# A change to a kernel

A Trainium2 kernel in raw Bass. Each change is traced through the code before it is run; then its result is given, and at the end why.

## The inputs

From the reference program:

~~~python
kernel_name = 'mk_dlrm_tower_d1_rec_r8_7601f8'
~~~

The reference program's inputs, by name, type and shape:

~~~text
dense_ctx: float32 [1024, 16]
ids: int32 [1024, 39]
tbl_0: float32 [12500, 16]
tbl_1: float32 [12500, 16]
tbl_2: float32 [125000, 16]
tbl_3: float32 [125000, 16]
tbl_4: float32 [125000, 16]
tbl_5: float32 [1000, 16]
tbl_6: float32 [1250, 16]
tbl_7: float32 [12500, 16]
tbl_8: float32 [1000, 16]
tbl_9: float32 [125000, 16]
tbl_10: float32 [1250, 16]
tbl_11: float32 [12500, 16]
tbl_12: float32 [1250, 16]
tbl_13: float32 [12500, 16]
tbl_14: float32 [125000, 16]
tbl_15: float32 [12500, 16]
tbl_16: float32 [125000, 16]
tbl_17: float32 [1000, 16]
tbl_18: float32 [125000, 16]
tbl_19: float32 [1250, 16]
tbl_20: float32 [125000, 16]
tbl_21: float32 [1000, 16]
tbl_22: float32 [12500, 16]
tbl_23: float32 [125000, 16]
tbl_24: float32 [12500, 16]
tbl_25: float32 [1000, 16]
tbl_26: float32 [12500, 16]
tbl_27: float32 [1000, 16]
tbl_28: float32 [1250, 16]
tbl_29: float32 [12500, 16]
tbl_30: float32 [12500, 16]
tbl_31: float32 [1000, 16]
tbl_32: float32 [1250, 16]
tbl_33: float32 [1250, 16]
tbl_34: float32 [125000, 16]
tbl_35: float32 [1250, 16]
tbl_36: float32 [125000, 16]
tbl_37: float32 [1250, 16]
tbl_38: float32 [125000, 16]
W_top1: float32 [208, 512]
b_top1: float32 [512]
W_top2: float32 [512, 256]
b_top2: float32 [256]
W_top3: float32 [256, 1]
L0_rec_W0: float32 [1521, 128]
L0_rec_W1: float32 [2496, 128]
~~~

## The kernel

This version passes the check below.

~~~python
from contextlib import ExitStack
import numpy as np
import concourse.bass as bass
from concourse import mybir
FIELDS, DIM, BATCH = 39, 16, 1024
HALF, WIDE = 64, 128
DENSE, TOP1, TOP2 = 16, 512, 256
P = 128
U = 512
S = U // DIM
UNITS = BATCH // S
RU = 4
ROUNDS = UNITS // RU
RS = RU * S
FB, FG = P // S, 10
CYC = 3
PAIR0 = FIELDS * CYC
NEAR, FAR = 4, 3
TILES0 = NEAR + FAR
HOP = 20
ROWS = FIELDS + HOP + CYC - 1
STORED = FB * FG
GI, SI = 8, 5
GJ, TJ = 16, 4
SPLIT = (2, 3, 2, 3)
PLAIN = tuple(SI - n for n in SPLIT)
SMAX, PMAX = max(SPLIT), max(PLAIN)
NSPLIT, NPLAIN = sum(SPLIT), sum(PLAIN)
S_AT = [sum(SPLIT[:t]) for t in range(TJ)]
P_AT = [sum(PLAIN[:t]) for t in range(TJ)]
ZS_BUFS, ZP_BUFS, HI_BUFS, LO_BUFS = 2, 3, 3, 3
DIRECT_DENSE = HALF + DENSE
M1, M2 = TOP1 // P, TOP2 // P
GROUPS = M1 + M2 + 1
def tower(nc, table, ids, id_base, w0_ij, w0_ji, w1_split, w1_plain, dense_t, w_top1, b_top1, w_top2, b_top2,
          w_top3, out):
    f32, f32r, i32 = mybir.dt.float32, mybir.dt.float32r, mybir.dt.int32
    ALU, ACT, AX = mybir.AluOpType, mybir.ActivationFunctionType, mybir.AxisListType
    x_dram = nc.dram_tensor("x_dram", (UNITS, ROWS, U), f32, kind="Internal").ap()
    h_dram = nc.dram_tensor("h_dram", (UNITS, HALF, U), f32, kind="Internal").ap()
    X_UNIT, H_UNIT = ROWS * U, HALF * U
    with ExitStack() as ctx:
        def sb(name, shape, dtype=f32):
            return ctx.enter_context(nc.sbuf_tensor(name, shape, dtype))
        def ps(name, shape):
            return ctx.enter_context(nc.psum_tensor(name, shape, f32))
        def sem(name):
            return ctx.enter_context(nc.semaphore(name))
        w0_sb = sb("w0_sb", [PAIR0, TILES0, WIDE])
        w1_sb = sb("w1_sb", [P, NPLAIN, WIDE])
        w1_hi = sb("w1_hi", [P, NSPLIT, WIDE], f32r)
        w1_lo = sb("w1_lo", [P, NSPLIT, WIDE], f32r)
        wt1_sb = sb("wt1_sb", [P, 2, TOP1])
        wt2_sb = sb("wt2_sb", [P, M1, TOP2])
        wt3_sb = sb("wt3_sb", [P, M2])
        bt1_sb = sb("bt1_sb", [P, M1])
        bt2_sb = sb("bt2_sb", [P, M2])
        ids_sb = sb("ids_sb", [P, UNITS * FG], i32)
        base_sb = sb("base_sb", [P, FG], i32)
        emb = [sb(f"emb{q}", [P, FG, DIM]) for q in range(RU)]
        own = sb("own", [PAIR0, U])
        hop = sb("hop", [PAIR0, U])
        near = sb("near", [PAIR0, NEAR, U])
        feat_rep = [sb(f"feat_rep{k}", [P, SI, U]) for k in range(2)]
        hid_rep = [sb(f"hid_rep{k}", [P, TJ, U]) for k in range(2)]
        z0 = sb("z0", [PAIR0, TILES0, U])
        zp = [sb(f"zp{k}", [P, PMAX, U]) for k in range(ZP_BUFS)]
        zs = [sb(f"zs{k}", [P, SMAX, U]) for k in range(ZS_BUFS)]
        z_hi = [sb(f"z_hi{k}", [P, SMAX, U], f32r) for k in range(HI_BUFS)]
        z_lo = [sb(f"z_lo{k}", [P, SMAX, U], f32r) for k in range(LO_BUFS)]
        act0 = [sb(f"act0_{k}", [P, U]) for k in range(2)]
        act1 = [sb(f"act1_{k}", [P, U]) for k in range(2)]
        low = sb("low", [P, BATCH])
        top0 = low[0:DIRECT_DENSE, :]
        y_sb = low[96:97, :]
        top1 = sb("top1", [P, BATCH])
        h1 = sb("h1", [P, M1, RS])
        h2 = sb("h2", [P, M2, RS])
        w0_back = z0[:, :, 0:WIDE]
        w1_whole = feat_rep[1][:].rearrange("p s u -> p (s u)")[:, 0:NSPLIT * WIDE].rearrange("p (n l) -> p n l", l=WIDE)
        cur0 = [ps(f"cur0_{k}", [P, U]) for k in range(2)]
        cur1 = [ps(f"cur1_{k}", [P, U]) for k in range(2)]
        hid_ps = [ps(f"hid_ps{k}", [P, U]) for k in range(2)]
        top_ps = ps("top_ps", [P, M1, RS])
        out_ps = ps("out_ps", [P, M1, RS])
        ids_in = sem("ids_in")
        rows_made = sem("rows_made")
        w0_in = sem("w0_in")
        w1_in = sem("w1_in")
        mlp_in = sem("mlp_in")
        w0_folded = sem("w0_folded")
        w1_rounded = sem("w1_rounded")
        w1_parted = sem("w1_parted")
        gathered = [sem(f"gathered{q}") for q in range(RU)]
        x_stored = [sem(f"x_stored{q}") for q in range(RU)]
        x_wrapped = [sem(f"x_wrapped{k}") for k in range(2)]
        pair_in = sem("pair_in")
        hop_in = sem("hop_in")
        feat_in = [sem(f"feat_in{k}") for k in range(2)]
        hid_in = [sem(f"hid_in{k}") for k in range(2)]
        hid_moved = sem("hid_moved")
        z0_made = sem("z0_made")
        zp_made = sem("zp_made")
        zs_made = sem("zs_made")
        hi_made = sem("hi_made")
        lo_made = sem("lo_made")
        cur0_done = sem("cur0_done")
        zp_used = sem("zp_used")
        split_used = sem("split_used")
        act0_done = sem("act0_done")
        act1_done = sem("act1_done")
        h_stored = [sem(f"h_stored{k}") for k in range(2)]
        sum0_done = sem("sum0_done")
        sum1_done = sem("sum1_done")
        mlp_mm = sem("mlp_mm")
        mlp_act = sem("mlp_act")
        y_stored = sem("y_stored")
        block = ctx.enter_context(nc.Block())
        @block.gpsimd
        def _(pool):
            pool.wait_ge(rows_made, 1)
            for u in range(UNITS):
                q = u % RU
                if u >= RU:
                    pool.wait_ge(x_stored[q], 16 * FB * (u // RU))
                for g in range(FG):
                    nc.gpsimd.indirect_dma_start(
                        emb[q][:, g, :], None, table,
                        bass.IndirectOffsetOnAxis(ids_sb[:, u * FG + g:u * FG + g + 1], 0)).then_inc(gathered[q], 16)
        @block.sync
        def _(sp):
            sp.dma_start(ids_sb[:], ids).then_inc(ids_in, 16)
            sp.dma_start(base_sb[:], id_base).then_inc(ids_in, 16)
            sp.dma_start(w0_sb[:], w0_ij).then_inc(w0_in, 16)
            sp.dma_start(w0_back, w0_ji).then_inc(w0_in, 16)
            sp.dma_start(w1_whole, w1_split).then_inc(w1_in, 16)
            sp.dma_start(w1_sb[:], w1_plain).then_inc(w1_in, 16)
            def store_x(u):
                q = u % RU
                sp.wait_ge(gathered[q], 16 * FG * (u // RU + 1))
                for fb in range(FB):
                    sp.dma_start(bass.AP(x_dram.tensor, u * X_UNIT + FG * fb * U, [[DIM, S], [U, FG], [1, DIM]]),
                                 emb[q][fb * S:(fb + 1) * S, :, :]).then_inc(x_stored[q], 16)
            def wrap_x(u):
                sp.wait_ge(x_stored[u % RU], 16 * FB * (u // RU + 1))
                sp.dma_start(bass.AP(x_dram.tensor, u * X_UNIT + STORED * U, [[U, ROWS - STORED], [1, U]]),
                             bass.AP(x_dram.tensor, u * X_UNIT + (STORED - FIELDS) * U, [[U, ROWS - STORED], [1, U]])
                             ).then_inc(x_wrapped[u % 2], 16)
            def load_pair(u):
                if u:
                    sp.wait_ge(z0_made, 2 * u)
                sp.wait_ge(x_wrapped[u % 2], 16 * (u // 2 + 1))
                sp.dma_start(own[:], bass.AP(x_dram.tensor, u * X_UNIT, [
                    [U, FIELDS], [0, CYC], [1, U]])).then_inc(pair_in, 16)
                sp.dma_start(near[:], bass.AP(x_dram.tensor, u * X_UNIT, [
                    [U, FIELDS], [NEAR * U, CYC], [1, NEAR * U]])).then_inc(pair_in, 16)
                sp.dma_start(hop[:], bass.AP(x_dram.tensor, u * X_UNIT + HOP * U, [
                    [U, FIELDS], [U, CYC], [1, U]])).then_inc(hop_in, 16)
            def load_feat(u):
                if u == 1:
                    sp.wait_ge(w1_parted, 1)
                if u >= 2:
                    sp.wait_ge(zp_made, TJ * (u - 1))
                sp.dma_start(feat_rep[u % 2][:], bass.AP(x_dram.tensor, u * X_UNIT, [
                    [0, GJ], [SI * U, GI], [1, SI * U]])).then_inc(feat_in[u % 2], 16)
            def store_hidden(u):
                sp.wait_ge(act0_done, u + 1)
                sp.dma_start(bass.AP(h_dram.tensor, u * H_UNIT, [[U, HALF], [1, U]]),
                             act0[u % 2][HALF:, :]).then_inc(h_stored[u % 2], 16)
            def load_hidden(u):
                if u >= 2:
                    sp.wait_ge(hid_moved, TJ * (u - 1))
                sp.wait_ge(h_stored[u % 2], 16 * (u // 2 + 1))
                sp.dma_start(hid_rep[u % 2][:], bass.AP(h_dram.tensor, u * H_UNIT, [
                    [TJ * U, GJ], [0, GI], [1, TJ * U]])).then_inc(hid_in[u % 2], 16)
            store_x(0)
            wrap_x(0)
            load_pair(0)
            load_feat(0)
            store_x(1)
            wrap_x(1)
            load_pair(1)
            store_hidden(0)
            load_hidden(0)
            store_x(2)
            wrap_x(2)
            load_pair(2)
            store_hidden(1)
            sp.dma_start(wt1_sb[0:HALF, 0, :], w_top1[0:HALF, :]).then_inc(mlp_in, 16)
            sp.dma_start(wt1_sb[:, 1, :], w_top1[HALF:HALF + P, :]).then_inc(mlp_in, 16)
            sp.dma_start(wt1_sb[HALF:DIRECT_DENSE, 0, :], w_top1[HALF + P:, :]).then_inc(mlp_in, 16)
            sp.dma_start(wt2_sb[:], w_top2.rearrange("(k p) m -> p k m", p=P)).then_inc(mlp_in, 16)
            sp.dma_start(wt3_sb[:], w_top3).then_inc(mlp_in, 16)
            sp.dma_start(bt1_sb[:], b_top1).then_inc(mlp_in, 16)
            sp.dma_start(bt2_sb[:], b_top2).then_inc(mlp_in, 16)
            sp.dma_start(top0[HALF:DIRECT_DENSE, :], dense_t).then_inc(mlp_in, 16)
            store_x(3)
            wrap_x(3)
            for u in range(UNITS):
                if u + 1 < UNITS:
                    load_feat(u + 1)
                    load_hidden(u + 1)
                if u + 3 < UNITS:
                    load_pair(u + 3)
                if u + 4 < UNITS:
                    store_x(u + 4)
                if u + 2 < UNITS:
                    store_hidden(u + 2)
                if u + 4 < UNITS:
                    wrap_x(u + 4)
            sp.wait_ge(mlp_act, GROUPS * ROUNDS)
            sp.dma_start(out.rearrange("b o -> o b"), y_sb[:]).then_inc(y_stored, 16)
            sp.wait_ge(y_stored, 16)
        @block.scalar
        def _(act):
            act.wait_ge(w1_in, 32)
            nc.scalar.activation(w1_hi[:], w1_whole, ACT.Copy).then_inc(w1_rounded, 1)
            def relu0(u):
                act.wait_ge(cur0_done, u + 1)
                if u >= 2:
                    act.wait_ge(h_stored[u % 2], 16 * (u // 2))
                    act.wait_ge(sum0_done, u - 1)
                nc.scalar.activation(act0[u % 2][:], cur0[u % 2][:], ACT.Relu).then_inc(act0_done, 1)
            def relu1(u):
                act.wait_ge(split_used, TJ * (u + 1))
                if u >= 2:
                    act.wait_ge(sum1_done, u - 1)
                nc.scalar.activation(act1[u % 2][:], cur1[u % 2][:], ACT.Relu).then_inc(act1_done, 1)
            def round_hi(u, t):
                n = TJ * u + t
                act.wait_ge(zs_made, n + 1)
                if n >= HI_BUFS:
                    act.wait_ge(split_used, n - HI_BUFS + 1)
                nc.scalar.activation(z_hi[n % HI_BUFS][:, 0:SPLIT[t], :], zs[n % ZS_BUFS][:, 0:SPLIT[t], :], ACT.Copy).then_inc(hi_made, 1)
            def move_hidden(n):
                u, t = divmod(n, TJ)
                if t == 0:
                    act.wait_ge(hid_in[u % 2], 16 * (u // 2 + 1))
                if n >= 2:
                    act.wait_ge(zp_made, n - 1)
                nc.scalar.activation(hid_ps[n % 2][:], hid_rep[u % 2][:, t, :], ACT.Copy).then_inc(hid_moved, 1)
            def mlp1(r):
                act.wait_ge(mlp_mm, 3 * r + 1)
                for m in range(M1):
                    nc.scalar.activation(h1[:, m, :], top_ps[:, m, :], ACT.Relu, bias=bt1_sb[:, m:m + 1]).then_inc(mlp_act, 1)
            def mlp2(r):
                act.wait_ge(mlp_mm, 3 * r + 2)
                for m in range(M2):
                    nc.scalar.activation(h2[:, m, :], out_ps[:, m, :], ACT.Relu, bias=bt2_sb[:, m:m + 1]).then_inc(mlp_act, 1)
            def mlp3(r):
                act.wait_ge(mlp_mm, 3 * r + 3)
                nc.scalar.activation(y_sb[:, r * RS:(r + 1) * RS], out_ps[0:1, M2, :], ACT.Copy).then_inc(mlp_act, 1)
            relu0(0)
            move_hidden(0)
            relu0(1)
            for u in range(UNITS):
                move_hidden(TJ * u + 1)
                round_hi(u, 0)
                if u:
                    relu1(u - 1)
                move_hidden(TJ * u + 2)
                round_hi(u, 1)
                if u + 2 < UNITS:
                    relu0(u + 2)
                r, q = u // RU - 1, u % RU
                if r >= 0 and q == 1:
                    act.wait_ge(mlp_in, 16 * 8)
                    mlp1(r)
                elif r >= 0 and q == 2:
                    mlp2(r)
                elif r >= 0 and q == 3:
                    mlp3(r)
                move_hidden(TJ * u + 3)
                round_hi(u, 2)
                if u + 1 < UNITS:
                    move_hidden(TJ * u + 4)
                round_hi(u, 3)
            relu1(UNITS - 1)
            mlp1(ROUNDS - 1)
            mlp2(ROUNDS - 1)
            mlp3(ROUNDS - 1)
        @block.vector
        def _(dve):
            dve.wait_ge(ids_in, 32)
            nc.vector.tensor_tensor(ids_sb[:].rearrange("p (u g) -> p u g", g=FG), ids_sb[:].rearrange("p (u g) -> p u g", g=FG),
                                    base_sb[:].unsqueeze(1).broadcast_to([P, UNITS, FG]), ALU.add).then_inc(rows_made, 1)
            dve.wait_ge(w0_in, 32)
            nc.vector.tensor_tensor(w0_sb[:], w0_sb[:], w0_back, ALU.add).then_inc(w0_folded, 1)
            dve.wait_ge(w1_rounded, 1)
            nc.vector.tensor_tensor(w1_lo[:], w1_whole, w1_hi[:].bitcast(f32), ALU.subtract).then_inc(w1_parted, 1)
            def make_z0(u):
                dve.wait_ge(pair_in, 32 * (u + 1))
                if u:
                    dve.wait_ge(cur0_done, u)
                else:
                    dve.wait_ge(w0_folded, 1)
                nc.vector.tensor_tensor(z0[:, 0:NEAR, :], near[:],
                                        own[:].unsqueeze(1).broadcast_to([PAIR0, NEAR, U]), ALU.mult).then_inc(z0_made, 1)
                dve.wait_ge(hop_in, 16 * (u + 1))
                nc.vector.tensor_tensor(z0[:, NEAR:, :], near[:, 0:FAR, :],
                                        hop[:].unsqueeze(1).broadcast_to([PAIR0, FAR, U]), ALU.mult).then_inc(z0_made, 1)
            def hidden(u, t, n):
                return hid_ps[t % 2][:].unsqueeze(1).broadcast_to([P, n, U])
            def make_split(u, t):
                n = TJ * u + t
                if n >= ZS_BUFS:
                    dve.wait_ge(lo_made, n - ZS_BUFS + 1)
                nc.vector.tensor_tensor(zs[n % ZS_BUFS][:, 0:SPLIT[t], :], feat_rep[u % 2][:, 0:SPLIT[t], :],
                                        hidden(u, t, SPLIT[t]), ALU.mult).then_inc(zs_made, 1)
            def make_plain(u, t):
                n = TJ * u + t
                if n >= ZP_BUFS:
                    dve.wait_ge(zp_used, n - ZP_BUFS + 1)
                nc.vector.tensor_tensor(zp[n % ZP_BUFS][:, 0:PLAIN[t], :], feat_rep[u % 2][:, SPLIT[t]:, :],
                                        hidden(u, t, PLAIN[t]), ALU.mult).then_inc(zp_made, 1)
            def make_lo(u, t):
                n = TJ * u + t
                dve.wait_ge(hi_made, n + 1)
                if n >= LO_BUFS:
                    dve.wait_ge(split_used, n - LO_BUFS + 1)
                nc.vector.tensor_tensor(z_lo[n % LO_BUFS][:, 0:SPLIT[t], :], zs[n % ZS_BUFS][:, 0:SPLIT[t], :],
                                        z_hi[n % HI_BUFS][:, 0:SPLIT[t], :].bitcast(f32), ALU.subtract).then_inc(lo_made, 1)
            def sum0(u):
                dve.wait_ge(act0_done, u + 1)
                nc.vector.tensor_reduce(top0[0:HALF, u * S:(u + 1) * S], act0[u % 2][0:HALF, :].rearrange("p (s d) -> p s d", d=DIM), AX.X, ALU.add).then_inc(sum0_done, 1)
            def sum1(u):
                dve.wait_ge(act1_done, u + 1)
                nc.vector.tensor_reduce(top1[:, u * S:(u + 1) * S], act1[u % 2][:].rearrange("p (s d) -> p s d", d=DIM), AX.X, ALU.add).then_inc(sum1_done, 1)
            make_z0(0)
            make_z0(1)
            sum0(0)
            sum0(1)
            for u in range(UNITS):
                if u + 2 < UNITS:
                    make_z0(u + 2)
                dve.wait_ge(feat_in[u % 2], 16 * (u // 2 + 1))
                for t in range(TJ):
                    dve.wait_ge(hid_moved, TJ * u + t + 1)
                    make_split(u, t)
                    make_plain(u, t)
                    make_lo(u, t)
                    if u and t == 1:
                        sum1(u - 1)
                if u + 2 < UNITS:
                    sum0(u + 2)
            sum1(UNITS - 1)
        @block.tensor
        def _(pe):
            def layer0(u):
                if u >= 2:
                    pe.wait_ge(act0_done, u - 1)
                pe.wait_ge(z0_made, 2 * u + 1)
                for t in range(NEAR):
                    nc.tensor.matmul(cur0[u % 2][:], w0_sb[:, t, :], z0[:, t, :], start=t == 0, stop=False)
                pe.wait_ge(z0_made, 2 * u + 2)
                for t in range(NEAR, TILES0):
                    last = nc.tensor.matmul(cur0[u % 2][:], w0_sb[:, t, :], z0[:, t, :], start=False, stop=t == TILES0 - 1)
                last.then_inc(cur0_done, 1)
            def layer1(u):
                bank = cur1[u % 2]
                for t in range(TJ):
                    n = TJ * u + t
                    pe.wait_ge(zp_made, n + 1)
                    if t == 0 and u >= 2:
                        pe.wait_ge(act1_done, u - 1)
                    for s in range(PLAIN[t]):
                        last = nc.tensor.matmul(bank[:], w1_sb[:, P_AT[t] + s, :], zp[n % ZP_BUFS][:, s, :],
                                                start=t == 0 and s == 0, stop=False)
                    last.then_inc(zp_used, 1)
                    pe.wait_ge(hi_made, n + 1)
                    for s in range(SPLIT[t]):
                        nc.tensor.matmul(bank[:], w1_hi[:, S_AT[t] + s, :], z_hi[n % HI_BUFS][:, s, :], start=False, stop=False)
                        nc.tensor.matmul(bank[:], w1_lo[:, S_AT[t] + s, :], z_hi[n % HI_BUFS][:, s, :], start=False, stop=False)
                    pe.wait_ge(lo_made, n + 1)
                    for s in range(SPLIT[t]):
                        last = nc.tensor.matmul(bank[:], w1_hi[:, S_AT[t] + s, :], z_lo[n % LO_BUFS][:, s, :], start=False,
                                                stop=t == TJ - 1 and s == SPLIT[t] - 1)
                    last.then_inc(split_used, 1)
            def mlp1(r):
                pe.wait_ge(mlp_in, 16 * 8)
                pe.wait_ge(sum0_done, RU * r + RU)
                pe.wait_ge(sum1_done, RU * r + RU)
                if r:
                    pe.wait_ge(mlp_act, GROUPS * (r - 1) + M1)
                for m in range(M1):
                    for part, src in enumerate((top0, top1)):
                        last = nc.tensor.matmul(top_ps[:, m, :], wt1_sb[0:src.shape[0], part, m * P:(m + 1) * P],
                                                src[:, r * RS:(r + 1) * RS], start=part == 0, stop=part == 1)
                last.then_inc(mlp_mm, 1)
            def mlp2(r):
                pe.wait_ge(mlp_act, GROUPS * r + M1)
                for m in range(M2):
                    for k in range(M1):
                        last = nc.tensor.matmul(out_ps[:, m, :], wt2_sb[:, k, m * P:(m + 1) * P], h1[:, k, :],
                                                start=k == 0, stop=k == M1 - 1)
                last.then_inc(mlp_mm, 1)
            def mlp3(r):
                pe.wait_ge(mlp_act, GROUPS * r + M1 + M2)
                for k in range(M2):
                    last = nc.tensor.matmul(out_ps[0:1, M2, :], wt3_sb[:, k:k + 1], h2[:, k, :],
                                            start=k == 0, stop=k == M2 - 1)
                last.then_inc(mlp_mm, 1)
            pe.wait_ge(w0_folded, 1)
            pe.wait_ge(x_stored[0], 16 * FB)
            for _ in range(8):
                nc.tensor.matmul(out_ps[:], w0_sb[:, 0, :], w0_sb[:, 0:U // WIDE, :], start=True, stop=True)
            layer0(0)
            layer0(1)
            pe.wait_ge(w1_parted, 1)
            for u in range(UNITS):
                r, q = u // RU - 1, u % RU
                if r >= 0 and q == 1:
                    mlp1(r)
                elif r >= 0 and q == 2:
                    mlp2(r)
                elif r >= 0 and q == 3:
                    mlp3(r)
                if u + 2 < UNITS:
                    layer0(u + 2)
                layer1(u)
            mlp1(ROUNDS - 1)
            mlp2(ROUNDS - 1)
            mlp3(ROUNDS - 1)
def pair_rows():
    ij = np.full((FIELDS, CYC, TILES0), -1)
    ji = ij.copy()
    def pair(i, c, t, a, b, far):
        if far <= FIELDS // 2:
            ij[i, c, t] = a * FIELDS + b
            if far:
                ji[i, c, t] = b * FIELDS + a
    for i in range(FIELDS):
        for c in range(CYC):
            for t in range(NEAR):
                pair(i, c, t, i, (i + NEAR * c + t) % FIELDS, NEAR * c + t)
            for t in range(FAR):
                pair(i, c, NEAR + t, (i + HOP + c) % FIELDS, (i + NEAR * c + t) % FIELDS, HOP + c - NEAR * c - t)
    return ij.reshape(PAIR0, TILES0), ji.reshape(PAIR0, TILES0)
def kernel(**inputs):
    import concourse.bacc as bacc
    from concourse.bass_utils import run_bass_kernel_spmd
    a = {k: np.asarray(v) for k, v in inputs.items()}
    tables = [a[f"tbl_{f}"] for f in range(FIELDS)]
    begin = np.cumsum([0] + [t.shape[0] for t in tables])[:FIELDS].astype(np.int32)
    fields = np.append(np.arange(FIELDS), 0)
    ids = a["ids"][:, fields].reshape(UNITS, S, FB, FG).transpose(2, 1, 0, 3).reshape(P, UNITS * FG)
    id_base = np.repeat(begin[fields].reshape(FB, FG), S, axis=0)
    w0 = a["L0_rec_W0"]
    w0 = np.concatenate([np.concatenate([w0[:, HALF:], w0[:, :HALF]], 1), np.zeros((1, WIDE), w0.dtype)])
    ij, ji = pair_rows()
    w1 = a["L0_rec_W1"].reshape(FIELDS, HALF, WIDE)
    w1 = np.concatenate([w1, np.zeros((GI * SI - FIELDS, HALF, WIDE), w1.dtype)])
    w1 = w1.reshape(GI, SI, GJ, TJ, WIDE).transpose(2, 0, 3, 1, 4).reshape(P, TJ, SI, WIDE)
    w1_split = np.concatenate([w1[:, t, :SPLIT[t]] for t in range(TJ)], 1)
    w1_plain = np.concatenate([w1[:, t, SPLIT[t]:] for t in range(TJ)], 1)
    arrays = {
        "table": np.concatenate(tables), "ids": ids, "id_base": id_base,
        "w0_ij": w0[ij], "w0_ji": w0[ji], "w1_split": w1_split, "w1_plain": w1_plain, "dense_t": a["dense_ctx"].T,
        "w_top1": a["W_top1"], "w_top2": a["W_top2"],
        "b_top1": a["b_top1"].reshape(-1, P).T, "b_top2": a["b_top2"].reshape(-1, P).T,
        "w_top3": a["W_top3"].reshape(-1, P).T,
    }
    arrays = {k: np.ascontiguousarray(v) for k, v in arrays.items()}
    nc = bacc.Bacc("TRN2", target_bir_lowering=False, num_devices=1)
    aps = {k: nc.dram_tensor(k, v.shape, mybir.dt.from_np(v.dtype), kind="ExternalInput").ap() for k, v in arrays.items()}
    out = nc.dram_tensor("out", (BATCH, 1), mybir.dt.float32, kind="ExternalOutput").ap()
    tower(nc, out=out, **aps)
    r = run_bass_kernel_spmd(nc, [arrays], core_ids=[0])
    return r.results[0]["out"]
~~~

## The check

Each version is built for the chip and then run in the instruction-level simulator with its race detector on. The run must end, and the outputs must be finite and agree with the reference within bounds. A version can fail by a data race, a semaphore race, a deadlock, NaN or inf, wrong values, a read of memory that it has not written, or a refusal by the build. The simulator fills memory that was never written with NaN and refuses most reads of bytes that still belong to an earlier tile.

## Change 1, to the kernel above

~~~diff
--- before.py
+++ after.py
@@ -20,6 +20,7 @@
 HOP = 20
 ROWS = FIELDS + HOP + CYC - 1
 STORED = FB * FG
+FIRST_WRAPS = [(STORED, 0, 1, FG), (STORED + FG - 1, 1, 0, FG), (STORED + 2 * FG - 1, 2, 0, ROWS - STORED - 2 * FG + 1)]
 GI, SI = 8, 5
 GJ, TJ = 16, 4
 SPLIT = (2, 3, 2, 3)
@@ -123,6 +124,8 @@
                 q = u % RU
                 if u >= RU:
                     pool.wait_ge(x_stored[q], 16 * FB * (u // RU))
+                if u == RU:
+                    pool.wait_ge(x_wrapped[0], 16 * len(FIRST_WRAPS))
                 for g in range(FG):
                     nc.gpsimd.indirect_dma_start(
                         emb[q][:, g, :], None, table,
@@ -141,6 +144,8 @@
                 for fb in range(FB):
                     sp.dma_start(bass.AP(x_dram.tensor, u * X_UNIT + FG * fb * U, [[DIM, S], [U, FG], [1, DIM]]),
                                  emb[q][fb * S:(fb + 1) * S, :, :]).then_inc(x_stored[q], 16)
+            def wraps(u):
+                return 16 * (u // 2 + 1) + (16 * (len(FIRST_WRAPS) - 1) if u % 2 == 0 else 0)
             def wrap_x(u):
                 sp.wait_ge(x_stored[u % RU], 16 * FB * (u // RU + 1))
                 sp.dma_start(bass.AP(x_dram.tensor, u * X_UNIT + STORED * U, [[U, ROWS - STORED], [1, U]]),
@@ -149,11 +154,13 @@
             def load_pair(u):
                 if u:
                     sp.wait_ge(z0_made, 2 * u)
-                sp.wait_ge(x_wrapped[u % 2], 16 * (u // 2 + 1))
+                else:
+                    sp.wait_ge(x_stored[0], 16 * FB)
+                sp.wait_ge(x_wrapped[u % 2], wraps(u))
+                sp.dma_start(near[:], bass.AP(x_dram.tensor, u * X_UNIT, [
+                    [U, FIELDS], [NEAR * U, CYC], [1, NEAR * U]])).then_inc(pair_in, 16)
                 sp.dma_start(own[:], bass.AP(x_dram.tensor, u * X_UNIT, [
                     [U, FIELDS], [0, CYC], [1, U]])).then_inc(pair_in, 16)
-                sp.dma_start(near[:], bass.AP(x_dram.tensor, u * X_UNIT, [
-                    [U, FIELDS], [NEAR * U, CYC], [1, NEAR * U]])).then_inc(pair_in, 16)
                 sp.dma_start(hop[:], bass.AP(x_dram.tensor, u * X_UNIT + HOP * U, [
                     [U, FIELDS], [U, CYC], [1, U]])).then_inc(hop_in, 16)
             def load_feat(u):
@@ -174,18 +181,17 @@
                 sp.dma_start(hid_rep[u % 2][:], bass.AP(h_dram.tensor, u * H_UNIT, [
                     [TJ * U, GJ], [0, GI], [1, TJ * U]])).then_inc(hid_in[u % 2], 16)
             store_x(0)
-            wrap_x(0)
             load_pair(0)
+            store_x(1)
             load_feat(0)
-            store_x(1)
             wrap_x(1)
             load_pair(1)
-            store_hidden(0)
-            load_hidden(0)
             store_x(2)
             wrap_x(2)
             load_pair(2)
-            store_hidden(1)
+            load_feat(1)
+            store_x(3)
+            wrap_x(3)
             sp.dma_start(wt1_sb[0:HALF, 0, :], w_top1[0:HALF, :]).then_inc(mlp_in, 16)
             sp.dma_start(wt1_sb[:, 1, :], w_top1[HALF:HALF + P, :]).then_inc(mlp_in, 16)
             sp.dma_start(wt1_sb[HALF:DIRECT_DENSE, 0, :], w_top1[HALF + P:, :]).then_inc(mlp_in, 16)
@@ -194,11 +200,10 @@
             sp.dma_start(bt1_sb[:], b_top1).then_inc(mlp_in, 16)
             sp.dma_start(bt2_sb[:], b_top2).then_inc(mlp_in, 16)
             sp.dma_start(top0[HALF:DIRECT_DENSE, :], dense_t).then_inc(mlp_in, 16)
-            store_x(3)
-            wrap_x(3)
             for u in range(UNITS):
+                if 0 < u < UNITS - 1:
+                    load_feat(u + 1)
                 if u + 1 < UNITS:
-                    load_feat(u + 1)
                     load_hidden(u + 1)
                 if u + 3 < UNITS:
                     load_pair(u + 3)
@@ -250,9 +255,22 @@
             def mlp3(r):
                 act.wait_ge(mlp_mm, 3 * r + 3)
                 nc.scalar.activation(y_sb[:, r * RS:(r + 1) * RS], out_ps[0:1, M2, :], ACT.Copy).then_inc(mlp_act, 1)
+            def store_hidden(u):
+                act.wait_ge(act0_done, u + 1)
+                act.dma_start(bass.AP(h_dram.tensor, u * H_UNIT, [[U, HALF], [1, U]]),
+                              act0[u % 2][HALF:, :]).then_inc(h_stored[u % 2], 16)
+            act.wait_ge(gathered[0], 16 * FG)
+            for row, fb, g0, g1 in FIRST_WRAPS:
+                act.dma_start(bass.AP(x_dram.tensor, row * U, [[DIM, S], [U, g1 - g0], [1, DIM]]),
+                              emb[0][fb * S:(fb + 1) * S, g0:g1, :]).then_inc(x_wrapped[0], 16)
             relu0(0)
+            store_hidden(0)
+            act.wait_ge(h_stored[0], 16)
+            act.dma_start(hid_rep[0][:], bass.AP(h_dram.tensor, 0, [
+                [TJ * U, GJ], [0, GI], [1, TJ * U]])).then_inc(hid_in[0], 16)
+            relu0(1)
+            store_hidden(1)
             move_hidden(0)
-            relu0(1)
             for u in range(UNITS):
                 move_hidden(TJ * u + 1)
                 round_hi(u, 0)
@@ -260,7 +278,7 @@
                     relu1(u - 1)
                 move_hidden(TJ * u + 2)
                 round_hi(u, 1)
-                if u + 2 < UNITS:
+                if 0 < u < UNITS - 2:
                     relu0(u + 2)
                 r, q = u // RU - 1, u % RU
                 if r >= 0 and q == 1:
@@ -275,6 +293,8 @@
                 if u + 1 < UNITS:
                     move_hidden(TJ * u + 4)
                 round_hi(u, 3)
+                if u == 0:
+                    relu0(2)
             relu1(UNITS - 1)
             mlp1(ROUNDS - 1)
             mlp2(ROUNDS - 1)
@@ -331,7 +351,7 @@
             sum0(0)
             sum0(1)
             for u in range(UNITS):
-                if u + 2 < UNITS:
+                if 0 < u < UNITS - 2:
                     make_z0(u + 2)
                 dve.wait_ge(feat_in[u % 2], 16 * (u // 2 + 1))
                 for t in range(TJ):
@@ -341,6 +361,8 @@
                     make_lo(u, t)
                     if u and t == 1:
                         sum1(u - 1)
+                    if u == 0 and t == 1:
+                        make_z0(2)
                 if u + 2 < UNITS:
                     sum0(u + 2)
             sum1(UNITS - 1)
@@ -376,6 +398,8 @@
                         last = nc.tensor.matmul(bank[:], w1_hi[:, S_AT[t] + s, :], z_lo[n % LO_BUFS][:, s, :], start=False,
                                                 stop=t == TJ - 1 and s == SPLIT[t] - 1)
                     last.then_inc(split_used, 1)
+                    if u == 0 and t == 1:
+                        layer0(2)
             def mlp1(r):
                 pe.wait_ge(mlp_in, 16 * 8)
                 pe.wait_ge(sum0_done, RU * r + RU)
@@ -415,7 +439,7 @@
                     mlp2(r)
                 elif r >= 0 and q == 3:
                     mlp3(r)
-                if u + 2 < UNITS:
+                if 0 < u < UNITS - 2:
                     layer0(u + 2)
                 layer1(u)
             mlp1(ROUNDS - 1)
~~~

### Trace

1. Diff in order.
- `FIRST_WRAPS`: three (row, fb, g0, g1) tuples.
- gpsimd: an extra `x_wrapped[0]` wait at u == 4, before `emb[0]` is refilled.
- `wraps(u)`: new thresholds for `x_wrapped`.
- `load_pair`: u = 0 waits on `x_stored[0]`; `near` is loaded before `own`.
- sync prologue: `wrap_x(0)`, `store_hidden(0)`, `load_hidden(0)` and `store_hidden(1)` removed; `load_feat(1)`, `store_x(3)` and `wrap_x(3)` moved up.
- sync loop: `load_feat(u + 1)` only for u > 0.
- scalar: its own `store_hidden`, three wrap DMAs from `emb[0]`, a load of `hid_rep[0]`; `relu0(2)` moved to the end of u = 0.
- vector: `make_z0(2)` moved after t = 1 of u = 0.
- tensor: `layer0(2)` moved into `layer1(0)` after t = 1; the loop's `layer0` bounded to match.

2. Constants: S = 32, UNITS = 32, FB = 4, FG = 10, STORED = 40, ROWS = 61. The old wrap copied rows 1..21 to rows 40..60. The tuples are (40,0,1,10), (49,1,0,10) and (59,2,0,2): 9 + 10 + 2 = 21 rows. Row 40 takes field 1, row 49 takes field 10, rows 59 and 60 take fields 20 and 21. Field fb·10+g sits in `emb[0][fb*32:(fb+1)*32, g, :]`, so the contents match the old wrap. Source shape [32, n, 16] equals the destination's counts, and the source's partitions come from dim 0 alone. Rows 40..60 are disjoint from `store_x(0)`'s rows 0..39.

3. Are the gathers finished when ScalarE's queue reads `emb[0]`? `act.wait_ge(gathered[0], 16 * FG)` asks for 160, the full count of ten gathers. The Trainium skill's DMA page says only the full count means all data landed. Can the gathers of u = 4 feed that wait? They come after `pool.wait_ge(x_wrapped[0], 48)`, which needs the three DMAs issued after the 160 wait. They cannot. The same pool wait, beside `x_stored[0]` at 64, keeps the refill behind every read of `emb[0]`.

4. `x_wrapped[0]` values: the three scalar DMAs give 48, then units 2, 4, 6 add 16 each. `wraps(0)` = 48, `wraps(2)` = 64, `wraps(4)` = 80, `wraps(30)` = 288 = 48 + 15·16. Could `wrap_x(2)` fill part of the 48? Sync issues it after `load_pair(0)` has passed 48. `wrap_x(4)` is issued after `load_pair(2)` passed 64. Odd units keep 16·(u//2+1). No mix is possible.

5. Unit 0's DRAM reads: `near` and `own` touch rows up to 46, `hop` up to 60. The removed `wrap_x(0)` took its `x_stored[0]` wait with it; the new `else: sp.wait_ge(x_stored[0], 16 * FB)` restores it, and 48 covers the wrapped rows. `load_feat(0)` reads rows 0..39, after the 64 wait on the same sequencer. Units 1 and 2 still pass `wrap_x`'s wait first. Swapping `near` and `own` leaves the total at 32 per unit, and `make_z0` waits for 32·(u+1).

6. `load_feat(1)` now precedes the loop and overwrites `w1_whole`'s bytes in `feat_rep[1]`. Its `sp.wait_ge(w1_parted, 1)` is still inside the function; `w1_parted` follows VectorE's read, which follows `w1_rounded`, ScalarE's read. In the loop, u = 1 loads feat 2 and u = 30 loads feat 31, so each unit is loaded once.

7. Hidden path. ScalarE's `store_hidden(0)` waits `act0_done` ≥ 1 before its DMA; completion of `relu0(0)` is therefore observed rather than assumed. The load of `hid_rep[0]` waits `h_stored[0]` ≥ 16, and `move_hidden(0)` waits `hid_in[0]` ≥ 16. Two queues now increment these semaphores; are they ordered? Sync's `store_hidden(2)` needs `act0_done` ≥ 3, and `relu0(2)` came after `h_stored[0]` ≥ 16. `relu0(3)` waits `h_stored[1]` ≥ 16, so store 3 follows store 1. Sync's `load_hidden(2)` waits `hid_moved` ≥ 4, which follows the scalar's `hid_in[0]` wait and the reads of `hid_rep[0]`. All ordered. `load_hidden(1)` on sync waits `h_stored[1]` ≥ 16, now supplied by scalar. HWDGE from ACT beside SP is legal by the skill's DMA page, and ScalarE's queue needs no SBUF port for it.

8. Deadlock, u = 0. Scalar prologue: w1 load, gathers, `relu0(0)`, hidden store and load, `relu0(1)` on `cur0_done` ≥ 2. That needs `make_z0(1)`, hence `load_pair(1)`, hence `z0_made` ≥ 2 from `make_z0(0)`, hence `x_wrapped[0]` = 48, which scalar issued before `relu0(0)`. No cycle. Sync's `load_pair(2)` needs `z0_made` ≥ 4, from `make_z0(1)` after `cur0_done` ≥ 1. `load_feat(0)` is issued before these waits.

9. Steady part of u = 0. Vector: sums 0 and 1, t = 0, t = 1, then `make_z0(2)` with `pair_in` ≥ 96, `cur0_done` ≥ 2, `hop_in` ≥ 48, all from loads issued before the loop. Tensor after t = 1: `layer0(2)` waits `act0_done` ≥ 1, `z0_made` ≥ 5 and 6. Vector reaches it after `make_lo(0, 1)`, which needs `hi_made` 2 from scalar's `round_hi(0, 1)`. Scalar goes on through `move_hidden(3)` (`zp_made` ≥ 2), `round_hi(0, 2)`, `move_hidden(4)` (`hid_in[1]`, `zp_made` ≥ 3), `round_hi(0, 3)` (`split_used` ≥ 1), then `relu0(2)` on `cur0_done` ≥ 3, which tensor signals before t = 2. Vector's `sum0(2)` comes after `make_lo(0, 3)`, so it holds nothing that `relu0(2)` needs. `load_pair(3)` on sync waits `z0_made` ≥ 6, reached there, and `move_hidden(4)`'s `load_hidden(1)` precedes it. It closes.

10. Bounds: `0 < u < UNITS - 2` runs u = 1..29, hence units 3..31; unit 2 has its special call on all three engines, once each. At u = 15, scalar makes `relu0(17)`, vector `make_z0(17)`, tensor `layer0(17)`, agreeing with `cur0_done` ≥ 17 in `make_z0(17)`.

11. PSUM: does `layer0(2)` disturb `layer1(0)`'s open group? `cur0[0]` and `cur1[0]` are each 512 fp32, separate banks of the eight, so `start` in one clears nothing in the other by the skill's PSUM page. `cur0[0]` was read by `relu0(0)`, and `act0_done` ≥ 1 covers that. `relu0(2)` rewrites `act0[0]` after `h_stored[0]` ≥ 16 and `sum0_done` ≥ 1. `z0` is rewritten after `cur0_done` ≥ 2.

12. Weighing: no open fault remains. The riskiest new access is the scalar queue's read of `emb[0]` against the gather of unit 4, closed by `pool.wait_ge(x_wrapped[0], 16 * len(FIRST_WRAPS))`. Semaphores shared by two DMA queues are the next risk and are ordered by steps 4 and 7. The forecast is a pass.

Verdict before the run: it passes the check (chance of passing: 90 in 100).

### Result

The version passed the check. It also gave the right result on a Trainium2 chip.

## Why change 1 passed

A near version failed with a data race:

~~~text
RaceCondition: Single-core race (core 0)
WRITE(emb0) without proper synchronization with prior op READ(emb0) that updates x_wrapped0 to 32, but this WRITE only waited on x_wrapped0 >= 0. Both are SDMA packets (numbered per (queue, engine) ring, over the whole run, in the order their producers registered them): prior is packets on HWDGE queue of Activation (qActDynamicHW) engines 0,1,2,3,4,5,6,7,8,9,10,11,12,13,14,15 (#1 on engine 0); current is packets on SWDGE queue 0 (qPoolDynamic) engines 0,1,2,3,4,5,6,7,8,9,10,11,12,13,14,15 (#40 on engine 0): different DMA queues, and nothing but a waited semaphore orders packets across queues.  [cut]
[cut]
~~~

From that version to this one:

~~~diff
--- before.py
+++ after.py
@@ -125,4 +125,6 @@
                 if u >= RU:
                     pool.wait_ge(x_stored[q], 16 * FB * (u // RU))
+                if u == RU:
+                    pool.wait_ge(x_wrapped[0], 16 * len(FIRST_WRAPS))
                 for g in range(FG):
                     nc.gpsimd.indirect_dma_start(
~~~

The change gives `emb[0]` a second reader. Before it, only `store_x(0)` on sync read `emb[0]` ahead of the refill at u = 4, and `pool.wait_ge(x_stored[q], 16 * FB * (u // RU))` held that refill behind those four stores. Now three DMAs on ScalarE's queue read `emb[0]` as well and count only into `x_wrapped[0]`, which the `x_stored` wait does not cover.

The line that keeps it right is `pool.wait_ge(x_wrapped[0], 16 * len(FIRST_WRAPS))` under `if u == RU:`, that is 48 before the unit 4 gathers overwrite `emb[0]`. The near version lacks exactly these two lines. Its message names WRITE(emb0) on the Pool's queue against the READ(emb0) that takes `x_wrapped0` to 32, the second of the three wraps, with the write having waited only on `x_wrapped0 >= 0`. Its write packet #40 on engine 0 fits the first gather of unit 4, after 40 gathers for units 0 to 3, if each gather puts one packet on that engine.

The rule is in the message: nothing but a waited semaphore orders packets across queues. The Trainium skill's DMA page agrees that nothing orders such DMAs except the full completion count. Later refills of `emb[0]` need no such wait, since only unit 0's wraps read it.

The trace in hindsight. Step 3 decided it: it found that the Pool wait for 48 holds the unit 4 gathers behind the scalar queue's reads. The near version's message confirms that this wait is what orders them. Step 12 named the same access as the riskiest.

Recounted: 9 + 10 + 2 = 21 rows; `wraps(2)` 64, `wraps(4)` 80, `wraps(30)` 288; `near` reaches row 38 + 8 + 3 = 49, since NEAR is 4, and `hop` row 20 + 38 + 2 = 60; u = 1..29 gives units 3..31. Step 5's limit of row 46 for `near` is false, without effect, since the wait for 48 covers all of rows 40..60.

The pass settles for the simulator the doubts over mixed increments in steps 4 and 7 and over a deadlock in steps 8 and 9; the chip run gave the right result too.

To carry over. When a change lets another DMA queue read a buffer that is refilled later, check that the refill also waits, directly or through a chain of waits, for the full count of the semaphore that the new reads increment, since a wait on the old reader's semaphore does not cover them unless the old reader was issued after a wait for them.
